# A change to a kernel

A Trainium2 kernel in raw Bass. Each change is traced through the code before it is run; then its result is given, and at the end why.

## The inputs

From the reference program:

~~~python
kernel_name = 'mk_hybrid_d1_jaxref_r8_5c95a9'
~~~

The reference program's inputs, by name, type and shape:

~~~text
L0_attn_a_x: float32 [8, 512, 128]
L0_attn_a_W_q: float32 [128, 128]
L0_attn_a_b_q: float32 [128]
L0_attn_a_W_k: float32 [128, 128]
L0_attn_a_b_k: float32 [128]
L0_attn_a_W_v: float32 [128, 128]
L0_attn_a_b_v: float32 [128]
L0_attn_a_W_o: float32 [128, 128]
L0_attn_a_b_o: float32 [128]
L0_attn_b_W_dq: float32 [64, 128]
L0_attn_b_W_uq: float32 [128, 64]
L0_attn_b_W_dkv: float32 [64, 128]
L0_attn_b_W_uk: float32 [128, 64]
L0_attn_b_W_uv: float32 [128, 64]
L0_attn_b_W_o: float32 [128, 128]
L0_ffn_scale: float32 [128]
L0_ffn_centroids: float32 [8, 128]
L0_ffn_up_w: float32 [8, 128, 512]
L0_ffn_down_w: float32 [8, 256, 128]
~~~

## The kernel

This version passes the check below. Parts that the changes do not touch are left out, as marked.

~~~python
from contextlib import ExitStack
import concourse.bass as bass
from concourse import mybir
F32, BF16, I32 = mybir.dt.float32, mybir.dt.bfloat16, mybir.dt.int32
ALU = mybir.AluOpType
ACT = mybir.ActivationFunctionType
AX = mybir.AxisListType
P = 128
LN_EPS = 1e-5
RMS_EPS = 1e-6
MASKED = -1e30
STACK = 48
# ... lines 13 to 16 left out
def hybrid_layers(nc, x_in, Wq, bq, Wk, bk, Wv, bv, Wo, bo, Wdq, Wuq, Wdkv, Wuk, Wuv, Wob, ffn_scale,
                  centroids, up_w, down_w, out):
    B, S, C = x_in.shape
    NT = S // P
    TILES = B * NT
    H = 16
    DH = C // H
    NJ = H // 2
    QUADS = H // 4
    SCALE = float(DH) ** -0.5
    L = Wdq.shape[0]
    E = centroids.shape[0]
    F = down_w.shape[1]
    FC = F // P
    SLOTS = (TILES * P + E * (P - 1)) // P
    GROUP = 3
# ... lines 33 to 35 left out
    with ExitStack() as ctx:
        def sb(name, shape, dt=F32):
            return ctx.enter_context(nc.sbuf_tensor(name, shape, dt))
        def psum(name, shape, dt=F32):
            return ctx.enter_context(nc.psum_tensor(name, shape, dt))
        def sem(name):
            return ctx.enter_context(nc.semaphore(name))
# ... lines 43 to 68 left out
        qf = sb("qf", [P, S])
        kf = sb("kf", [P, S])
        q_rest = sb("q_rest", [P, S])
        k_rest = sb("k_rest", [P, S])
        q3 = sb("q3", [P, 3, S], BF16)
        k3 = sb("k3", [P, 3, S], BF16)
        q_stack = sb("q_stack", [P, 2, NJ, S], BF16)
        k_stack = sb("k_stack", [P, 2, NJ, S], BF16)
# ... lines 77 to 94 left out
        o_T = sb("o_T", [P, 2, S])
        recip = sb("recip", [P, NT, 4])
        attn = sb("attn", [P, NT, C])
        attnT = sb("attnT", [P, S])
# ... lines 99 to 102 left out
        centT = sb("centT", [P, E])
        cent_m2T = sb("cent_m2T", [P, E])
# ... lines 105 to 110 stand in the diff
        tile_no = sb("tile_no", [P, TILES])
        token_no = sb("token_no", [P, 1])
        unused_row = sb("unused_row", [P, SLOTS])
# ... lines 114 to 117 left out
        farther = sb("farther", [P, TILES, E])
        candidate = sb("candidate", [P, TILES, E])
# ... lines 120 to 126 stand in the diff
        slots_i = sb("slots_i", [P, 2, E], I32)
        slots_of = sb("slots_of", [P, E])
# ... lines 129 to 134 left out
        token_of = sb("token_of", [P, SLOTS])
        unused = sb("unused", [P, SLOTS])
        partition_of = sb("partition_of", [P, SLOTS])
# ... lines 138 to 140 left out
        slot_hot = q_stack[:, 1].rearrange("p j s -> p (j s)")[:, 0:TILES * 3 * SLOTS].rearrange(
            "p (t n s) -> p t n s", n=3, s=SLOTS)
        slot_past = sb("slot_past", [1, SLOTS, E])
        slot_f = sb("slot_f", [1, SLOTS])
        slot_expert = sb("slot_expert", [1, SLOTS], I32)
        rows = sb("rows", [P, 2, GROUP, C])
# ... lines 147 to 155 left out
        s_ps = [psum(f"s_ps{i}", [P, S]) for i in range(3)]
# ... lines 157 to 164 left out
        bias_ready = sem("bias_ready")
        consts_ready = sem("consts_ready")
        pool_step = sem("pool_step")
        ones_ready = sem("ones_ready")
# ... lines 169 to 183 left out
        xT_ready = sem("xT_ready")
# ... lines 185 to 187 left out
        qf_ready = sem("qf_ready")
        kf_ready = sem("kf_ready")
        v_ready = sem("v_ready")
        q3_ready = sem("q3_ready")
        k3_ready = sem("k3_ready")
        q3_saved = sem("q3_saved")
# ... lines 194 to 199 stand in the diff
        maxT_full = sem("maxT_full")
        maxT_ready = sem("maxT_ready")
# ... lines 202 to 222 left out
        place_ready = sem("place_ready")
# ... lines 224 to 227 left out
        setup_step = sem("setup_step")
# ... lines 229 to 234 stand in the diff
        x_saved = sem("x_saved")
# ... lines 236 to 249 left out
        N_LOADS, N_LATE_LOADS = 6, 12
# ... lines 251 to 259 stand in the diff
        def run_slots(eng, layer, slot):
            b0 = layer * B
            for n in range(QUADS + 1):
                slot(b0 + n // QUADS, n // QUADS % 2, b0 // 2, n % QUADS)
            with eng.Fori(b0 // 2, b0 // 2 + B // 2 - 1) as i:
# ... lines 265 to 268 left out
            for n in range(QUADS * (B - 1) + 1, QUADS * (B + 1) + 1):
                slot(b0 + n // QUADS, n // QUADS % 2, b0 // 2 + n // QUADS // 2, n % QUADS)
# ... lines 271 to 278 left out
        def _(sp):
            def load(dst, src, loaded=loaded):
                sp.dma_start(dst, src).then_inc(loaded, 16)
# ... lines 282 to 304 left out
            def place_max(g, p, q):
                sp.wait_ge(max_parts_ready, 4 * g + q + 1)
                for half in range(2):
                    for part in range(MROWS):
                        row = half * 64 + STACK + part
                        dst = q_stack[row:row + 1, p, 2 * q:2 * q + 2, :]
# ... lines 311 to 317 stand in the diff
                    r = slice(64 * half, 64 * half + 64)
                    for slot, n, part, part_step in runs:
                        src = (parts[r, part:part + n, :] if part_step else
                               parts[r, part, :].unsqueeze(1).broadcast_to([64, n, S]))
                        sp.dma_start(rows[half, slot:slot + n].rearrange("s r t -> r s t"), src).then_inc(saved, 16)
# ... lines 323 to 325 left out
                save_rows(g, k3_ready, k3, k_rows, K_RUNS, k3_saved)
# ... lines 327 to 332 stand in the diff
                    for half in range(2):
                        sp.dma_start(stack[half * 64:half * 64 + STACK, p, 4 * pair:4 * pair + 4, :],
                                     rows[half].rearrange("s (d j) t -> (s d) j t", j=NJ)[:, 4 * pair:4 * pair + 4, :]
                                     ).then_inc(stacked[p][pair], 16)
            def save_x(ffn):
                for b in range(B):
                    sp.wait_ge(xs_ready, ffn * B + b + 1)
                    sp.dma_start(x_rows[b * S:(b + 1) * S, :].rearrange("(t p) c -> p t c", p=P),
                                 x_routed[:, b * NT:(b + 1) * NT, :]).then_inc(x_saved, 16)
            def load_y(ffn):
                for k in range(2):
                    sp.wait_ge(y_saved[k], 16 * GROUP * GROUPS_OF[k] * (ffn + 1))
# ... lines 345 to 348 left out
            for layer in range(2):
                if layer == 1:
                    sp.wait_ge(stacked[1][1], 64 * (B // 2))
# ... lines 352 to 355 left out
                def slot(g, p, h, q):
                    g1, p1, q1 = earlier(g, p, h, q, 1)
                    if q == 2 and within(g + 1, layer):
                        sp.wait_ge(stacked[p][1], 64 * (h + 1))
                        sp.sem_inc(sp_waited, 1)
# ... lines 361 to 364 left out
                    if q >= 2 and within(g + 1, layer):
                        if not (isinstance(g, int) and g == layer * B):
                            sp.wait_ge(st_full, 40 * g - 20 if q == 2 else 40 * g)
                            sp.sem_inc(sp_waited, 1)
# ... lines 369 to 372 left out
            with sp.Fori(0, B) as i:
                sp.wait_ge(y_added, B + i + 1)
                sp.dma_start(out[i].rearrange("(t p) c -> p t c", p=P),
                             x_sb[:, bass.ds(i * NT, NT), :]).then_inc(stored, 16)
            sp.wait_ge(stored, 16 * B)
        @block.gpsimd
        def _(pool):
            def settle():
                pool.sem_inc(pool_waited, 1)
            def step(ins, n):
                ins.then_inc(pool_step, 1)
# ... lines 384 to 389 stand in the diff
            pool.tensor_copy(ident_bf[:], ident[:]).then_inc(consts_ready, 1)
            step(pool.memset(mask2[:], 0.0), 3)
            pool.affine_select(out=mask2[:], in_=mask2[:], compare_op=ALU.is_ge, fill=MASKED, base=0,
                               pattern=[[0, 2], [-1, P]], channel_multiplier=1).then_inc(consts_ready, 1)
            step(pool.memset(mask2T[:], 0.0), 4)
            pool.affine_select(out=mask2T[:], in_=mask2T[:], compare_op=ALU.is_ge, fill=MASKED, base=0,
# ... lines 396 to 402 stand in the diff
                                                   (tile_no, [[1, TILES]], 0, 0), (token_no, [[0, 1]], 1, 1),
                                                   (unused_row, [[P, SLOTS]], TILES * P + 1, 1)):
                pool.iota(numbers[:], pattern=pattern, base=base, channel_multiplier=step_p,
# ... lines 406 to 415 stand in the diff
            pool.memset(credit[:, 1:2], 0.0).then_inc(q3_ready, 1)
            pool.memset(credit[:, 8:9], 0.0).then_inc(rstd_ready, 1)
            STEP0 = 4
            STEPS = 2 + 4
            def attention_root(layer, part):
                tiles = slice(0, NT) if part == 0 else slice(NT, TILES)
                n = 2 * layer + part + 1
                pool.wait_ge(att_mean_ready, n)
                pool.tensor_scalar(att_var_eps[:, tiles], att_mean_var[:, tiles, 1], LN_EPS, None,
                                   ALU.add).then_inc(att_root_step, 1)
# ... lines 426 to 428 left out
            def split_queries(g, base):
                pool.wait_ge(qf_ready, g + 1)
                settle()
                step(pool.tensor_tensor(out=q_rest[:], in0=qf[:], in1=q3[:, 0, :], op=ALU.subtract), base + 1)
                step(pool.tensor_copy(q3[:, 1, :], q_rest[:]), base + 2)
                pool.tensor_tensor(out=q3[:, 2, :], in0=q_rest[:], in1=q3[:, 1, :],
                                   op=ALU.subtract).then_inc(q3_ready, 1)
            def split_max(g, base, q):
# ... lines 437 to 439 left out
                pool.tensor_tensor(out=max_parts[:, q, 1, :], in0=neg_maxT[:, q, :],
                                   in1=max_parts[:, q, 0, :], op=ALU.subtract).then_inc(max_parts_ready, 1)
            def ffn_root(g, ffn):
                n = [6 * g]
                def next_reads(ins):
                    ins.then_inc(ffn_pool_step, 1)
                    n[0] = n[0] + 1
                    pool.wait_ge(ffn_pool_step, n[0])
                    settle()
                tiles = bass.ds((g - ffn * B) * NT, NT)
                half = minus_half[:, 0:NT]
                pool.wait_ge(mean_ready, g + 1)
                settle()
                next_reads(pool.tensor_scalar(rms[:, 0, :], batch_mean_var[:, :, 1], LN_EPS, None, ALU.add))
                next_reads(pool.tensor_tensor(out=rms[:, 1, :], in0=rms[:, 0, :], in1=half, op=ALU.pow))
                next_reads(pool.tensor_tensor(out=rms[:, 2, :], in0=batch_mean_var[:, :, 1], in1=rms[:, 1, :],
                                              op=ALU.mult))
                next_reads(pool.tensor_tensor(out=rms[:, 3, :], in0=rms[:, 2, :], in1=rms[:, 1, :], op=ALU.mult))
                next_reads(pool.tensor_scalar(rms[:, 4, :], rms[:, 3, :], RMS_EPS, None, ALU.add))
                next_reads(pool.tensor_tensor(out=rms[:, 5, :], in0=rms[:, 4, :], in1=half, op=ALU.pow))
# ... lines 460 to 465 stand in the diff
                    if w >= 2:
                        pool.wait_ge(rowsT_full, w0 + w - 1)
                    for j in range(GROUP):
                        n = GROUP * w + j
                        pool.indirect_dma_start(rows[:, w % 2, j, :], None, x_rows,
                                                bass.IndirectOffsetOnAxis(ap=read_row[:, n:n + 1], axis=0)
                                                ).then_inc(rows_loaded[w % 2], 16)
                def send(w):
                    pool.wait_ge(y_copied, w0 + w + 1)
                    for j in range(GROUP):
                        n = GROUP * w + j
                        pool.indirect_dma_start(y_rows, bass.IndirectOffsetOnAxis(ap=write_row[:, n:n + 1], axis=0),
# ... lines 478 to 486 left out
                        send(w - 1)
# ... lines 488 to 498 stand in the diff
                        else:
                            n = base + q - 1 + (2 if q >= 2 and within(g + 1, layer) else 0)
                        split_max(g1, n, q1)
                    if q == 1 and within(g + 1, layer):
                        split_queries(g + 1, base + 1)
# ... lines 504 to 509 stand in the diff
                return [(k, NT - 1, 0)]
# ... lines 511 to 520 left out
        def _(pe):
            def mm(o, l, r, start=True, stop=True, **kw):
                return pe.matmul(o, l, r, start=start, stop=stop, skip_group_check=True, **kw)
            pe.wait_ge(consts_ready, 7)
            mm(s_ps[0][:, 0:P], ident_bf[:], ident_bf[:]).then_inc(xT_full, 1)
            mm(s_ps[1][:, 0:P], ident_bf[:], ident_bf[:]).then_inc(pv_done, PT_BUFS)
            mm(s_ps[2][:, 0:P], ident_bf[:], ident_bf[:]).then_inc(oTT_full, OT_BUFS)
# ... lines 528 to 532 left out
            def fold():
# ... lines 534 to 538 left out
                mm(a_ps[:, 0:C], w_dq[:], w_uqT[:]).then_inc(fold_done, 1)
                mm(d_ps[:, 0:C], w_uqT[:], w_dq[:]).then_inc(fold_done, 1)
                pe.wait_ge(fold_copied, 4)
                mm(a_ps[:L, 0:C], w_uk[:], qeffT[:]).then_inc(fold_done, 1)
                mm(d_ps[:L, 0:C], w_uv[:], w_obT[:]).then_inc(fold_done, 1)
                pe.wait_ge(fold_copied, 6)
                mm(a_ps[:, 0:C], w_dkv[:], keffT[:]).then_inc(fold_done, 1)
                mm(d_ps[:, 0:C], w_dkv[:], veff[:]).then_inc(fold_done, 1)
# ... lines 547 to 549 left out
            def transpose_x(g):
                pe.wait_ge(xn_ready, g + 1)
                for t in range(NT):
# ... lines 553 to 565 stand in the diff
                        ins = mm(a_ps[:, tok(t)], ones_row[:], b_v[:, 0, :], start=False)
                ins.then_inc(v_full, 1)
            def scores(g, p, q, u):
                half, k = u % 2, u // 2
                n = 40 * g + 10 * q + u
                pe.wait_ge(s_free, S_BANKS + n if 10 * q + u == 0 else n + 1)
                ps = s_ps[(10 * q + u) % S_BANKS]
                if k < 2:
                    mm(ps[:, 3 * P:4 * P], ident_bf[:], mask2[:, 0, :], start=True, stop=False)
                elif k < 4:
                    mm(ps[:, 2 * P:4 * P], ident_bf[:], mask2[:], start=True, stop=False)
# ... lines 577 to 585 left out
            def scores_T(g, p, q, u):
                half, k = u % 2, u // 2
# ... lines 588 to 627 left out
            def transpose_attn(g):
                pe.wait_ge(attn_ready, 4 * g + 4)
                for t in range(NT):
                    ins = pe.transpose(a_ps[:, tok(t)], attn[:, t, :], ident[:, :])
                ins.then_inc(attnT_full, 1)
            def project_out(g):
                pe.wait_ge(attnT_ready, 1 + g + 1)
                for t in range(NT):
                    mm(d_ps[:, tok(t)], attnT[:, tok(t)], w_o[:], start=(t == 0), stop=False)
                    ins = mm(d_ps[:, tok(t)], ones_row[:], b_o[:], start=False)
# ... lines 638 to 647 stand in the diff
                pe.wait_ge(xs_ready, ffn * B + b + 1)
                for t in range(NT):
                    ins = pe.transpose(XT_PS[b % 2][:, tok(t)], x_routed[:, b * NT + t, :], ident[:, :])
                ins.then_inc(xsT_full, 1)
# ... lines 652 to 662 stand in the diff
                             slot_hot[:, t, 1:3, :].rearrange("p n s -> p (n s)"), start=(t == 0),
                             stop=(t == TILES - 1))
                ins.then_inc(tokens_full, 1)
            def experts(ffn):
                w0 = ffn * GROUPS
                hT_ps = (st_ps[0], st_ps[1], pv_ps)
                def transpose_rows(k, m):
                    pe.wait_ge(rows_loaded[k], 16 * GROUP * (m + 1 + GROUPS_OF[k] * ffn))
                    for j in range(GROUP):
                        ins = pe.transpose(a_ps[:, j * P:(j + 1) * P], rows[:, k, j, :], ident[:, :])
# ... lines 673 to 710 left out
                transpose_hidden(GROUPS - 1)
                down(GROUPS - 1)
# ... lines 713 to 720 stand in the diff
                def slot(g, p, h, q):
                    g1, p1, q1 = earlier(g, p, h, q, 1)
# ... lines 723 to 727 left out
                    for u in range(10):
# ... lines 729 to 736 left out
                        if q == 1 and within(g + 1, layer):
                            if u == 4:
                                pe.wait_ge(v_ready, 1 + g + 1)
                                if layer == 0 and within(g - 2, layer):
# ... lines 741 to 749 stand in the diff
                            transpose_max(g1, q1, g, q, layer)
                        if q == 0 and layer == 0 and within(g - 2, layer):
                            if u == 1:
                                pe.wait_ge(v_ready, 1 + (g if not isinstance(g, int) else min(g + 1, b0 + B)))
# ... lines 754 to 760 left out
                        if u == 6 and within(g4, layer):
# ... lines 762 to 766 left out
                                d_ps_left(g, q, layer)
# ... lines 768 to 774 stand in the diff
                route(B - 1, layer)
# ... lines 776 to 779 left out
                pe.wait_ge(place_ready, layer + 1)
# ... lines 781 to 786 stand in the diff
            act.copy(credit[0:1, 6:7], ones_row[0:1, 0:1]).then_inc(v_ready, 1)
            act.copy(credit[32:33, 4:5], ones_mat[32:33, 0:1]).then_inc(attnT_ready, 1)
            def copy_xT(g):
                act.wait_ge(xT_full, 1 + g + 1)
                act.copy(xnT[:], a_ps[:]).then_inc(xT_ready, 1)
            def scale_xT(b, ffn):
# ... lines 793 to 796 left out
                act.activation(xsT[b % 2][:], XT_PS[b % 2][:], ACT.Identity, scale=scale_col[:, 0:1])
                act.activation(xsT_sq[b % 2][:], XT_PS[b % 2][:], ACT.Square, scale=scale_col[:, 0:1]
                               ).then_inc(norm_sq_ready, 1)
            def expert_group(w):
                for j in range(GROUP):
                    act.wait_ge(up_full, GROUP * w + j + 1)
                    act.activation(gate[:, j, :], s_ps[j][:, F:2 * F], ACT.Silu).then_inc(gate_ready, 1)
            def number_partitions(ffn):
                act.wait_ge(slots_marked, ffn + 1)
                act.activation(slot_hot[:, :, 2, :], slot_hot[:, :, 0, :], ACT.Identity,
# ... lines 807 to 810 left out
                               scale=scale_col[:, 0:1]).then_inc(rowsT_ready, 1)
# ... lines 812 to 825 stand in the diff
            def copy_v(g, p):
                act.wait_ge(v_full, g + 1)
                ins = act.copy(v_ext[:, p, :, :, 0:DH], a_ps[:].rearrange("p (t h d) -> p t h d", t=NT, h=H))
# ... lines 829 to 835 left out
            def copy_oT(g, q):
# ... lines 837 to 839 left out
                act.copy(o_T[:, q % 2, :], pv_ps[:]).then_inc(oT_ready, 1)
# ... lines 841 to 849 stand in the diff
                    if within(g - 1, layer):
                        copy_oT(g - 1, q)
                    for u in range(10):
# ... lines 853 to 856 left out
                        if q == 1 and within(g + 1, layer):
# ... lines 858 to 872 stand in the diff
                number_partitions(layer)
# ... lines 874 to 880 left out
        def _(dve):
            def split_columns(dst, src):
                for half in range(2):
                    ins = dve.tensor_copy(
# ... lines 885 to 892 stand in the diff
                ins = split_columns((w_q, w_k)[n][:, 0, :], w_natural[:, n, :])
# ... lines 894 to 896 left out
            dve.tensor_copy(b_qk[:].rearrange("p n e -> p (n e)"), d_ps[:, 0:2 * E]).then_inc(bias_ready, 1)
# ... lines 898 to 928 left out
            def normalize(g, layer, tiles=range(NT)):
                if 0 in tiles:
                    dve.wait_ge(att_rstd_ready, 2 * layer + (1 if isinstance(g, int) and g == layer * B else 2))
# ... lines 932 to 938 left out
            def row_max(g, q, u):
                half, k = u % 2, u // 2
                dve.wait_ge(s_full, 40 * g + 10 * q + u + 1)
                ps = s_ps[(10 * q + u) % S_BANKS]
                out_ = neg_max[:, q, :].rearrange("p (h j t) -> p h j t", h=2, j=2)[:, half]
                if k == 4:
                    ins = dve.tensor_reduce(out_[:, :, 1], ps[:].rearrange("p (h w) -> p h w", h=2),
                                            axis=AX.X, op=ALU.max, negate=True)
                else:
                    for head, t, col in s_bank(k):
                        ins = dve.tensor_reduce(out_[:, head, t:t + 1], ps[:, col:col + (t + 1) * P],
                                                axis=AX.X, op=ALU.max, negate=True)
                ins.then_inc(s_free, 1)
# ... lines 952 to 957 stand in the diff
                dve.wait_ge(k_split_step, 2 * g + 1)
                dve.tensor_copy(k3[:, 1, :], k_rest[:]).then_inc(k_split_step, 1)
                dve.wait_ge(k_split_step, 2 * g + 2)
                dve.tensor_tensor(out=k3[:, 2, :], in0=k_rest[:], in1=k3[:, 1, :],
                                  op=ALU.subtract).then_inc(k3_ready, 1)
            def divide(g, q, layer, base):
# ... lines 964 to 967 left out
                dve.wait_ge(dve_step, base + 1)
                dve.tensor_tensor(out=attn[:, :, 32 * q:32 * q + 32].rearrange("p t (h d) -> p t h d", h=4),
                                  in0=o[:, :, :, 0:DH], in1=recip[:][:, :, :, None].broadcast_to([P, NT, 4, DH]),
                                  op=ALU.mult).then_inc(attn_ready, 1)
            CHOOSE_STEPS, PLACE_STEPS = 4, 23
            def ffn_normalize(b, ffn):
                done = ffn * B + b
                if b == 0:
                    dve.wait_ge(pv_done, PT_BUFS + QUADS * B * (ffn + 1) - 1)
# ... lines 977 to 989 left out
                dve.tensor_tensor(out=x_sb[:, b * NT:b * NT + NT, :], in0=xl[:], in1=x_sb[:, b * NT:b * NT + NT, :],
                                  op=ALU.add).then_inc(skip_added, 1)
            def choose(ffn, base):
                def next_reads(ins, n):
                    ins.then_inc(ffn_step, 1)
                    dve.wait_ge(ffn_step, base + n)
# ... lines 996 to 1008 left out
            def places(ffn, base):
                n = [base]
                def next_reads(ins):
                    ins.then_inc(ffn_step, 1)
                    n[0] += 1
                    dve.wait_ge(ffn_step, n[0])
# ... lines 1015 to 1029 left out
                while shift < E:
                    next_reads(dve.tensor_tensor(out=slots_f[:, 1 - j, E:], in0=slots_f[:, j, E:],
                                                 in1=slots_f[:, j, E - shift:2 * E - shift], op=ALU.add))
                    j, shift = 1 - j, 2 * shift
                next_reads(dve.tensor_tensor(out=base_row[:], in0=slots_f[:, j, E:], in1=slots_of[:],
                                             op=ALU.subtract))
                next_reads(dve.scalar_tensor_tensor(
                    out=place[:, 0], in0=base_row[:].unsqueeze(2).broadcast_to([P, E, TILES]), scalar=float(P),
                    in1=counts[:, k, :, PAD - 1:PAD - 1 + TILES], op0=ALU.mult, op1=ALU.add))
                next_reads(dve.tensor_tensor(out=place[:, 1], in0=s_ps[0][:, 0:E * TILES].rearrange(
                    "p (e t) -> p e t", e=E), in1=place[:, 0], op=ALU.add))
# ... lines 1041 to 1051 stand in the diff
                dve.tensor_copy(slot_of[:], place_i[:, 1])
                next_reads(dve.tensor_copy(row_of[:], place_i[:, 2]))
# ... lines 1054 to 1065 stand in the diff
                dve.wait_ge(tokens_step, 2 * ffn + 1)
                dve.scalar_tensor_tensor(out=token_of[:], in0=tile, scalar=float(P), in1=partition_of[:],
                                         op0=ALU.mult, op1=ALU.add)
                dve.scalar_tensor_tensor(out=unused[:], in0=partition_of[:], scalar=0.0, in1=unused_row[:],
                                         op0=ALU.is_equal, op1=ALU.mult).then_inc(tokens_step, 1)
                dve.wait_ge(tokens_step, 2 * ffn + 2)
                dve.tensor_scalar(read_row[:], token_of[:], -1.0, 0.0, ALU.add, ALU.max)
                dve.scalar_tensor_tensor(out=write_row[:], in0=token_of[:], scalar=-1.0, in1=unused[:],
                                         op0=ALU.add, op1=ALU.add).then_inc(tokens_ready, 1)
                assert n[0] - base == PLACE_STEPS, n[0] - base
            hT_ps = (st_ps[0], st_ps[1], pv_ps)
            def gate_hidden(w):
                for j in range(GROUP):
                    dve.wait_ge(gate_ready, GROUP * w + j + 1)
                    dve.tensor_tensor(out=hidden[:, j, :], in0=s_ps[j][:, 0:F], in1=gate[:, j, :],
                                      op=ALU.mult).then_inc(hidden_ready, 1)
# ... lines 1082 to 1107 left out
            def fold_copies():
# ... lines 1109 to 1128 left out
                dve.tensor_tensor(out=cent_sqT[:], in0=centT[:], in1=centT[:], op=ALU.mult).then_inc(fold_copied, 1)
            def add_y(b):
                dve.wait_ge(returned[b], 16)
                dve.tensor_tensor(out=x_sb[:, b * NT:(b + 1) * NT, :], in0=y_routed[:, b * NT:(b + 1) * NT, :],
                                  in1=x_sb[:, b * NT:(b + 1) * NT, :], op=ALU.add).then_inc(y_added, 1)
                dve.wait_ge(y_added, b + 1)
            def start_batch(layer, b):
                if layer == 0:
                    dve.wait_ge(loaded_x[min(b, 1)], 16 if b == 0 else 16 * (B - 1))
                else:
                    add_y(b)
                attention_means(layer, b)
# ... lines 1141 to 1149 stand in the diff
                    fold_copies()
                def slot(g, p, h, q):
                    g1, p1, q1 = earlier(g, p, h, q, 1)
                    if q == 0 and layer == 1 and within(g - 2, layer):
# ... lines 1154 to 1160 stand in the diff
                            row_max(g, q, u)
                        if u == 2 and within(g1, layer):
# ... lines 1163 to 1169 left out
                        if q == 0 and within(g - 2, layer):
                            if u == 4 and layer == 0:
                                dve.wait_ge(proj_full, g - 1)
                                dve.tensor_tensor(out=x_tile(g - 2, 0, 0, NT),
                                                  in0=d_ps[:].rearrange("p (t c) -> p t c", t=NT),
                                                  in1=x_tile(g - 2, 0, 0, NT), op=ALU.add).then_inc(x_updated, 1)
# ... lines 1176 to 1181 left out
                base = 1 + layer * (CHOOSE_STEPS + PLACE_STEPS)
# ... lines 1183 to 1185 left out
                if layer == 1:
                    for b in range(B):
                        dve.wait_ge(returned[b], 16 * 2)
                        dve.tensor_tensor(out=x_sb[:, b * NT:(b + 1) * NT, :], in0=y_routed[:, b * NT:(b + 1) * NT, :],
                                          in1=x_sb[:, b * NT:(b + 1) * NT, :], op=ALU.add).then_inc(y_added, 1)
# ... lines 1191 to 1210 left out
~~~

## The check

Each version is built for the chip and then run in the instruction-level simulator with its race detector on. The run must end, and the outputs must be finite and agree with the reference within bounds. A version can fail by a data race, a semaphore race, a deadlock, NaN or inf, wrong values, a read of memory that it has not written, or a refusal by the build. The simulator fills memory that was never written with NaN and refuses most reads of bytes that still belong to an earlier tile. The race detector takes semaphore waits and drains, with what follows from them, as order. Queue order serves between TensorE's matmuls and transposes, except in the row-tile case below; on another engine it does not order a compute instruction's write after an earlier compute instruction's read, whatever the distance. It also counts as data races, when nothing orders them, two engines on one PSUM bank and 32-partition quadrant, reads included; two matmuls from different row tiles of one tiling mode into one bank and quadrant; and two Pool instructions in which different Q7 cores both read or both write the same 16 partitions, the cores being counted from each operand's start partition. A wait on an engine's compute instruction covers its earlier compute instructions. Most reads of SBUF or PSUM bytes last written under another tensor's name are refused, padding included.

## Change 1, to the kernel above

~~~diff
--- before.py
+++ after.py
@@ -105,6 +105,8 @@
         cent_sqT = sb("cent_sqT", [P, E])
         ones_mat = sb("ones_mat", [P, P])
         before = sb("before", [P, P])
+        before_bf = sb("before_bf", [P, P], BF16)
+        ones_bf = sb("ones_bf", [P, P], BF16)
         expert_row = sb("expert_row", [P, TILES, E])
         slot_no = sb("slot_no", [P, SLOTS])
         row_no = sb("row_no", [P, P])
@@ -120,7 +122,7 @@
         chosen = sb("chosen", [P, TILES])
         xsT = (xnT, qf)
         xsT_sq = (kf, q_rest)
-        one_hot = sb("one_hot", [P, E, TILES])
+        one_hot = sb("one_hot", [P, E, TILES], BF16)
         PAD = TILES // 2
         counts = sb("counts", [P, 2, E, PAD + TILES])
         slots_f = sb("slots_f", [P, 2, 2 * E])
@@ -194,6 +196,7 @@
         k3_saved = sem("k3_saved")
         stacked = [[sem(f"stacked{i}_{pair}") for pair in range(2)] for i in range(2)]
         k_split_step = sem("k_split_step")
+        q_split_step = sem("q_split_step")
         ordered = sem("ordered")
         s_full = sem("s_full")
         s_free = sem("s_free")
@@ -229,6 +232,7 @@
         slots_marked = sem("slots_marked")
         rows_marked = sem("rows_marked")
         slots_numbered = sem("slots_numbered")
+        tiles_numbered = sem("tiles_numbered")
         tokens_full = sem("tokens_full")
         tokens_ready = sem("tokens_ready")
         tokens_step = sem("tokens_step")
@@ -251,9 +255,10 @@
         GROUPS_OF = ((GROUPS + 1) // 2, GROUPS // 2)
         XT_PS = (s_ps[0], s_ps[1])
         dist = s_ps[2][:, 0:TILES * E].rearrange("p (t e) -> p t e", e=E)
-        ROUTED_AT = {QUADS * B + 2: range(3), QUADS * B + 3: range(3, 6), QUADS * B + 4: range(6, 7)}
-        def routed_in(g, q, layer):
-            return ROUTED_AT.get(QUADS * (g - layer * B) + q, ()) if isinstance(g, int) else ()
+        NORMALIZED_AT = {QUADS * B + 2: range(3), QUADS * B + 3: range(3, 6), QUADS * B + 4: range(6, 7)}
+        TRANSPOSED_AT = {QUADS * B + 2: range(3), QUADS * B + 3: range(3, 4), QUADS * B + 4: range(4, 7)}
+        def routed_in(at, g, q, layer):
+            return at.get(QUADS * (g - layer * B) + q, ()) if isinstance(g, int) else ()
         block = ctx.enter_context(nc.Block())
         def tok(t):
             return slice(t * P, (t + 1) * P)
@@ -311,7 +316,6 @@
                         sp.dma_start(dst.rearrange("o j (t q) -> o (j t) q", q=P),
                                      max_parts[8 * half:8 * half + 8, q, part, :]
                                      ).then_inc(max_placed[q % 2], 16)
-            sp.wait_ge(ones_ready, 2)
             def save_rows(g, ready, parts, rows, runs, saved):
                 sp.wait_ge(ready, 1 + g + 1)
                 for half in range(2):
@@ -327,6 +331,8 @@
             def save_queries(g):
                 save_rows(g, q3_ready, q3, q_rows, Q_RUNS, q3_saved)
             def load_stacks(g, p, pair):
+                if isinstance(g, int) and g < 2:
+                    sp.wait_ge(ones_ready, 2 * g + 2)
                 sp.wait_ge(k3_saved, 96 * g + 96)
                 sp.wait_ge(q3_saved, 96 * g + 96)
                 for rows, stack in ((k_rows, k_stack), (q_rows, q_stack)):
@@ -384,6 +390,7 @@
                 pool.wait_ge(pool_step, n)
                 if not isinstance(n, int):
                     settle()
+            pool.memset(ones_mat[:], 1.0).then_inc(setup_step, 2)
             step(pool.memset(ident[:], 0.0), 1)
             step(pool.affine_select(out=ident[:], in_=ident[:], compare_op=ALU.not_equal, fill=1.0, base=0,
                                     pattern=[[-1, P]], channel_multiplier=1), 2)
@@ -396,7 +403,6 @@
                                pattern=[[0, 2], [1, P]], channel_multiplier=-1).then_inc(consts_ready, 1)
             pool.memset(ones_row[:], 1.0).then_inc(consts_ready, 1)
             pool.memset(minus_half[:], -0.5).then_inc(consts_ready, 1)
-            pool.memset(ones_mat[:], 1.0).then_inc(setup_step, 1)
             pool.iota(expert_row[:], pattern=[[0, TILES], [1, E]], base=0, channel_multiplier=0,
                       allow_small_or_imprecise_dtypes=True).then_inc(setup_step, 1)
             for numbers, pattern, base, step_p in ((slot_no, [[1, SLOTS]], 0, 0), (row_no, [[1, P]], 0, 0),
@@ -406,10 +412,13 @@
                           allow_small_or_imprecise_dtypes=True).then_inc(setup_step, 1)
             pool.memset(counts[:], 0.0).then_inc(setup_step, 1)
             pool.memset(slots_f[:], 0.0).then_inc(setup_step, 1)
-            pool.wait_ge(setup_step, 9)
+            pool.wait_ge(setup_step, 10)
             pool.affine_select(out=before[:], in_=ones_mat[:], compare_op=ALU.is_gt, fill=0.0, base=0,
                                pattern=[[1, P]], channel_multiplier=-1).then_inc(setup_step, 1)
-            pool.wait_ge(setup_step, 10)
+            pool.wait_ge(setup_step, 11)
+            pool.tensor_copy(before_bf[:], before[:]).then_inc(setup_step, 1)
+            pool.tensor_copy(ones_bf[:], ones_mat[:]).then_inc(setup_step, 1)
+            pool.wait_ge(setup_step, 13)
             pool.memset(v_ext[:], 0.0).then_inc(consts_ready, 1)
             pool.wait_ge(consts_ready, 6)
             pool.memset(v_ext[:, :, :, :, DH:DH + 1], 1.0).then_inc(consts_ready, 1)
@@ -460,6 +469,11 @@
                 pool.tensor_tensor(out=rstd[:, tiles], in0=rms[:, 1, :], in1=ones_mat[:, 0:NT], op=ALU.mult)
                 pool.tensor_tensor(out=both_rstd[:, tiles], in0=rms[:, 5, :], in1=rms[:, 1, :],
                                    op=ALU.mult).then_inc(rstd_ready, 1)
+            def number_tiles(ffn):
+                pool.wait_ge(slots_marked, ffn + 1)
+                pool.tensor_tensor(out=slot_hot[:, :, 1, :], in0=slot_hot[:, :, 0, :],
+                                   in1=tile_no[:].unsqueeze(2).broadcast_to([P, TILES, SLOTS]),
+                                   op=ALU.mult).then_inc(tiles_numbered, 1)
             def move_rows(ffn):
                 w0 = ffn * GROUPS
                 def fetch(w):
@@ -488,11 +502,10 @@
                 send(GROUPS - 1)
             for layer in range(2):
                 attention_root(layer, 0)
-                split_queries(layer * B, STEP0 + STEPS * layer * B)
                 attention_root(layer, 1)
                 def slot(g, p, h, q):
                     g1, p1, q1 = earlier(g, p, h, q, 1)
-                    base = STEP0 + 2 + STEPS * g
+                    base = STEP0 - 2 * layer + STEPS * g
                     if within(g1, layer):
                         if q == 0:
                             n = base - 1 if within(g, layer) else base - 1 - 2
@@ -504,6 +517,7 @@
                     if q == 0 and within(g - 2, layer):
                         ffn_root(g - 2, layer)
                 run_slots(pool, layer, slot)
+                number_tiles(layer)
                 move_rows(layer)
         def s_bank(k):
             if k < 2:
@@ -553,13 +567,13 @@
                     ins = pe.transpose(a_ps[:, tok(t)], xn[:, t, :], ident[:, :])
                 ins.then_inc(xT_full, 1)
             def project_q(g, layer):
-                pe.wait_ge(xT_ready, g + 1)
+                pe.wait_ge(kf_ready, g + 1)
                 mm(a_ps[:], w_q[:, layer, :], xnT[:]).then_inc(q_full, 1)
             def project_k(g, layer):
-                pe.wait_ge(qf_ready, g + 1)
+                pe.wait_ge(xT_ready, g + 1)
                 mm(a_ps[:], w_k[:, layer, :], xnT[:]).then_inc(k_full, 1)
             def project_v(g, layer):
-                pe.wait_ge(kf_ready, g + 1)
+                pe.wait_ge(qf_ready, g + 1)
                 for t in range(NT):
                     ins = mm(a_ps[:, tok(t)], xnT[:, tok(t)], w_v[:, layer, :], start=(t == 0), stop=(layer == 1))
                     if layer == 0:
@@ -638,10 +652,11 @@
                 ins.then_inc(proj_full, 1)
             def distances(b, ffn):
                 pe.wait_ge(norm_sq_ready, ffn * B + b + 1)
+                if b == 0:
+                    mm(dist, ones_mat[:], cent_sqT[:].unsqueeze(1).broadcast_to([P, TILES, E]), start=True, stop=False)
                 for t in range(NT):
                     o = dist[:, b * NT + t, :]
-                    mm(o, xsT[b % 2][:, tok(t)], cent_m2T[:], start=(b == 0 and t == 0), stop=False)
-                    mm(o, ones_mat[:], cent_sqT[:], start=False, stop=False)
+                    mm(o, xsT[b % 2][:, tok(t)], cent_m2T[:], start=False, stop=False)
                     ins = mm(o, xsT_sq[b % 2][:, tok(t)], ones_mat[:, 0:E], start=False)
                 ins.then_inc(dist_full, 1)
             def route(b, ffn):
@@ -652,11 +667,12 @@
                 if b > 0:
                     distances(b - 1, ffn)
             def count_tokens():
-                mm(s_ps[0][:, 0:E * TILES], before[:], one_hot[:].rearrange("p e t -> p (e t)"))
-                mm(s_ps[1][:, 0:E * TILES], ones_mat[:], one_hot[:].rearrange("p e t -> p (e t)")
+                mm(s_ps[0][:, 0:E * TILES], before_bf[:], one_hot[:].rearrange("p e t -> p (e t)"))
+                mm(s_ps[1][:, 0:E * TILES], ones_bf[:], one_hot[:].rearrange("p e t -> p (e t)")
                    ).then_inc(counts_full, 1)
             def find_tokens(ffn):
                 pe.wait_ge(slots_numbered, ffn + 1)
+                pe.wait_ge(tiles_numbered, ffn + 1)
                 pe.wait_ge(rows_marked, ffn + 1)
                 for t in range(TILES):
                     ins = mm(s_ps[0][:, 0:2 * SLOTS], row_hot[:, t, :],
@@ -713,8 +729,8 @@
             for layer in range(2):
                 b0 = layer * B
                 transpose_x(b0)
+                project_k(b0, layer)
                 project_q(b0, layer)
-                project_k(b0, layer)
                 project_v(b0, layer)
                 if layer == 0:
                     fold()
@@ -741,9 +757,9 @@
                                     pe.wait_ge(attnT_ready, g)
                                 transpose_x(g + 1)
                             if u == 6:
+                                project_k(g + 1, layer)
+                            if u == 8:
                                 project_q(g + 1, layer)
-                            if u == 8:
-                                project_k(g + 1, layer)
                         if q == 3 and u == 1 and within(g + 1, layer):
                             project_v(g + 1, layer)
                         if u == 1 and within(g1, layer):
@@ -768,7 +784,7 @@
                             transpose_o(g4, q)
                         if u in VALUES_AT and within(g3, layer):
                             weigh_values(g3, p3, q3_, VALUES_AT.index(u))
-                    for b in routed_in(g, q, layer):
+                    for b in routed_in(TRANSPOSED_AT, g, q, layer):
                         route(b, layer)
                 run_slots(pe, layer, slot)
                 pe.wait_ge(x_updated, 1 + B * (layer + 1))
@@ -781,6 +797,13 @@
                 experts(layer)
         @block.scalar
         def _(act):
+            def fill_ones(p):
+                act.wait_ge(setup_step, 2)
+                for half in range(2):
+                    rows = slice(half * 64 + 32, half * 64 + 64)
+                    act.copy(k_stack[rows, p, :, :].rearrange("r j s -> r (j s)"),
+                             ones_mat[rows, 0:1].broadcast_to([32, NJ * S])).then_inc(ones_ready, 1)
+            fill_ones(0)
             act.wait_ge(consts_ready, 7)
             act.copy(credit[0:1, 4:5], ones_row[0:1, 0:1]).then_inc(exp_done, ST_BANKS)
             act.copy(credit[0:1, 5:6], ones_row[0:1, 0:1]).then_inc(oT_ready, 1)
@@ -812,14 +835,14 @@
             def copy_q(g, layer):
                 act.wait_ge(q_full, g + 1)
                 act.wait_ge(q3_ready, g + 1)
-                if layer == 0:
-                    act.wait_ge(bias_ready, 1)
                 bias = {"bias": b_qk[:, 0, 0:1]} if layer == 0 else {}
                 act.activation(q3[:, 0, :], a_ps[:], ACT.Identity, **bias)
                 act.activation(qf[:], a_ps[:], ACT.Identity, **bias).then_inc(qf_ready, 1)
             def copy_k(g, layer):
                 act.wait_ge(k_full, g + 1)
                 act.wait_ge(k3_ready, g + 1)
+                if layer == 0:
+                    act.wait_ge(bias_ready, 1)
                 bias = {"bias": b_qk[:, 1, 0:1]} if layer == 0 else {}
                 act.activation(k3[:, 0, :], a_ps[:], ACT.Identity, **bias)
                 act.activation(kf[:], a_ps[:], ACT.Identity, **bias).then_inc(kf_ready, 1)
@@ -841,9 +864,11 @@
             for layer in range(2):
                 b0 = layer * B
                 copy_xT(b0)
+                copy_k(b0, layer)
                 copy_q(b0, layer)
-                copy_k(b0, layer)
                 copy_v(b0, 0)
+                if layer == 0:
+                    fill_ones(1)
                 def slot(g, p, h, q):
                     g2, p2, q2 = earlier(g, p, h, q, 2)
                     g3, p3, q3_ = earlier(g, p, h, q, 3)
@@ -858,15 +883,15 @@
                             if u == 5:
                                 copy_xT(g + 1)
                             if u == 7:
+                                copy_k(g + 1, layer)
+                            if u == 9:
                                 copy_q(g + 1, layer)
-                            if u == 9:
-                                copy_k(g + 1, layer)
                         if q == 3 and u == 2 and within(g + 1, layer):
                             copy_v(g + 1, 1 - p)
                         if q == 0 and u == 2 and layer == 0 and within(g - 2, layer):
                             act.wait_ge(attnT_full, g - 1)
                             act.copy(attnT[:], a_ps[:]).then_inc(attnT_ready, 1)
-                    for b in routed_in(g, q, layer):
+                    for b in routed_in(TRANSPOSED_AT, g, q, layer):
                         scale_xT(b, layer)
                 run_slots(act, layer, slot)
                 scale_xT(B - 1, layer)
@@ -885,8 +910,6 @@
                         dst[:, half * 64:half * 64 + 64].rearrange("p (d q h) -> p d q h", q=QUADS, h=2),
                         src.rearrange("p (q r h d) -> p r d q h", q=QUADS, r=2, h=2)[:, half])
                 return ins
-            for half in range(2):
-                dve.memset(k_stack[half * 64 + 32:half * 64 + 64, :, :, :], 1.0).then_inc(ones_ready, 1)
             dve.wait_ge(loaded, 16 * N_LOADS)
             for n in range(2):
                 split_columns(b_ordered[:, n, :], b_natural[:, n, :])
@@ -952,6 +975,14 @@
             def copy_maxT(g, q):
                 dve.wait_ge(maxT_full, 4 * g + q + 1)
                 dve.tensor_copy(neg_maxT[:, q, :], d_ps[0:16, 0:P]).then_inc(maxT_ready, 1)
+            def split_first_queries(layer):
+                dve.wait_ge(qf_ready, layer * B + 1)
+                dve.tensor_tensor(out=q_rest[:], in0=qf[:], in1=q3[:, 0, :], op=ALU.subtract).then_inc(q_split_step, 1)
+                dve.wait_ge(q_split_step, 2 * layer + 1)
+                dve.tensor_copy(q3[:, 1, :], q_rest[:]).then_inc(q_split_step, 1)
+                dve.wait_ge(q_split_step, 2 * layer + 2)
+                dve.tensor_tensor(out=q3[:, 2, :], in0=q_rest[:], in1=q3[:, 1, :],
+                                  op=ALU.subtract).then_inc(q3_ready, 1)
             def split_keys(g):
                 dve.wait_ge(kf_ready, g + 1)
                 dve.tensor_tensor(out=k_rest[:], in0=kf[:], in1=k3[:, 0, :], op=ALU.subtract).then_inc(k_split_step, 1)
@@ -1041,11 +1072,6 @@
                 next_reads(dve.tensor_tensor(out=place[:, 2], in0=place[:, 1], in1=one_hot[:], op=ALU.mult))
                 next_reads(dve.tensor_reduce(place_f[:], place[:, 2].rearrange("p e t -> p t e"), axis=AX.X,
                                              op=ALU.add))
-                next_reads(dve.tensor_tensor(out=slot_past[:], in0=slot_no[0:1, :].unsqueeze(2).broadcast_to([1, SLOTS, E]),
-                                             in1=slots_f[0:1, j, E:].unsqueeze(1).broadcast_to([1, SLOTS, E]),
-                                             op=ALU.is_ge))
-                next_reads(dve.tensor_reduce(slot_f[:], slot_past[:], axis=AX.X, op=ALU.add))
-                dve.tensor_scalar(slot_expert[:], slot_f[:], float(E - 1), None, ALU.min).then_inc(place_ready, 1)
                 next_reads(dve.tensor_copy(place_i[:, 0], place_f[:]))
                 dve.tensor_scalar(place_i[:, 1], place_i[:, 0], P.bit_length() - 1, None, ALU.arith_shift_right)
                 next_reads(dve.tensor_scalar(place_i[:, 2], place_i[:, 0], P - 1, None, ALU.bitwise_and))
@@ -1054,12 +1080,14 @@
                 dve.tensor_tensor(out=slot_hot[:, :, 0, :], in0=slot_no[:].unsqueeze(1).broadcast_to([P, TILES, SLOTS]),
                                   in1=slot_of[:].unsqueeze(2).broadcast_to([P, TILES, SLOTS]),
                                   op=ALU.is_equal).then_inc(slots_marked, 1)
-                dve.wait_ge(slots_marked, ffn + 1)
-                dve.tensor_tensor(out=slot_hot[:, :, 1, :], in0=slot_hot[:, :, 0, :],
-                                  in1=tile_no[:].unsqueeze(2).broadcast_to([P, TILES, SLOTS]), op=ALU.mult)
                 dve.tensor_tensor(out=row_hot, in0=row_no[:].unsqueeze(1).broadcast_to([P, TILES, P]),
                                   in1=row_of[:].unsqueeze(2).broadcast_to([P, TILES, P]),
                                   op=ALU.is_equal).then_inc(rows_marked, 1)
+                next_reads(dve.tensor_tensor(out=slot_past[:], in0=slot_no[0:1, :].unsqueeze(2).broadcast_to([1, SLOTS, E]),
+                                             in1=slots_f[0:1, j, E:].unsqueeze(1).broadcast_to([1, SLOTS, E]),
+                                             op=ALU.is_ge))
+                next_reads(dve.tensor_reduce(slot_f[:], slot_past[:], axis=AX.X, op=ALU.add))
+                dve.tensor_scalar(slot_expert[:], slot_f[:], float(E - 1), None, ALU.min).then_inc(place_ready, 1)
                 dve.wait_ge(tokens_full, ffn + 1)
                 tile, partition = s_ps[0][:, 0:SLOTS], s_ps[0][:, SLOTS:2 * SLOTS]
                 dve.tensor_copy(partition_of[:], partition).then_inc(tokens_step, 1)
@@ -1141,9 +1169,11 @@
             for layer in range(2):
                 start_batch(layer, 0)
                 normalize(layer * B, layer)
-                for b in range(1, 4):
-                    start_batch(layer, b)
+                start_batch(layer, 1)
+                start_batch(layer, 2)
                 split_keys(layer * B)
+                start_batch(layer, 3)
+                split_first_queries(layer)
                 for b in range(4, B):
                     start_batch(layer, b)
                 if layer == 0:
@@ -1154,7 +1184,7 @@
                         dve.wait_ge(attn_ready, 4 * g - 4)
                         dve.tensor_tensor(out=x_tile(g - 2, 1, 0, NT), in0=attn[:], in1=x_tile(g - 2, 1, 0, NT),
                                           op=ALU.add).then_inc(x_updated, 1)
-                    for b in routed_in(g, q, layer):
+                    for b in routed_in(NORMALIZED_AT, g, q, layer):
                         ffn_normalize(b, layer)
                     for u in range(10):
                         if within(g, layer):
~~~

### Trace

**1. Hunks in order.**
- SBUF: adds `before_bf`, `ones_bf` [128,128] BF16; `one_hot` becomes BF16.
- Semaphores: adds `q_split_step`, `tiles_numbered`.
- `ROUTED_AT` splits into `NORMALIZED_AT` (DVE) and `TRANSPOSED_AT` (PE, ACT).
- SP: the global `ones_ready` wait moves into `load_stacks` as `2 * g + 2` for g < 2.
- Pool: the `ones_mat` memset goes first and adds 2 to `setup_step`; later thresholds become 10, 11, 13; two bf16 copies are added.
- Pool: `number_tiles` is added; the first `split_queries` of each layer goes; `base` changes.
- PE: k is projected before q; `distances` uses one broadcast matmul; `count_tokens` uses bf16; `find_tokens` gains a wait.
- ACT: `fill_ones`; the `bias_ready` wait moves to `copy_k`; k is copied before q.
- DVE: the `k_stack` memset goes; `split_first_queries` is added; the `slot_past` block moves later; the slot 1 multiply goes; start order changes.

**2. Setup counts.** Is threshold 10 reached exactly? `ones_mat` gives 2, `expert_row` 1, five iotas 5, `counts` 1 and `slots_f` 1: 10. The affine_select gives 11 and the two copies 13. `before_bf` reads `before` after wait 11; `ones_bf` reads `ones_mat` after wait 10. PE waits `consts_ready` 7, whose last increments follow wait 13, so both bf16 copies are written before `count_tokens`.

Can ACT's `wait_ge(setup_step, 2)` be met by two other increments? `step(pool.memset(ident...), 1)` makes Pool wait on an instruction after the `ones_mat` memset, and that covers the memset. `expert_row` is issued later, so only the memset's own increment of 2 meets the wait. Closed.

**3. The ones rows.** `fill_ones(p)` writes rows 32–63 and 96–127 of `k_stack[:, p]`; its input starts at the same partitions, and each call adds 2 to `ones_ready`. Does a DMA into rows 32–47 race with the fill? The DMA for g=0 waits 2 and the one for g=1 waits 4. Both g are ints: `run_slots` unrolls n=0..4, so at g=0, q=2 the next batch is int 1. Later g lies behind these waits on SP. The fill of p=1 follows `copy_v(b0, 0)`, which needs only the first batch's projections, so SP at wait 4 closes no cycle. PE reads rows 48–49 after `stacked`, behind SP's wait. The choice of p in the hidden `load_stacks` calls is not printed; `stacked[p]` follows parity in the printed slots.

**4. k before q.** In the prologue `project_k` waits `xT_ready` g+1, `copy_k` gives `kf_ready`, `project_q` waits it, `copy_q` gives `qf_ready`, and `project_v` waits that. Every `a_ps` overwrite waits for the previous ACT read. In the loop PE issues k at u=6 and q at u=8, ACT copies at u=7 and u=9: the same alternation. `bias_ready` is waited in `copy_k`, ahead of `copy_q` on ACT, so q's bias is covered.

Does the earlier write of `k3[:, 0]` hit the save DMA of the previous batch? `load_stacks(g)` waits `k3_saved` 96g+96, and scores of g need `stacked` before slot q=1 of g reaches u=6. `k_full` carries this to ACT. `k3_ready` g+1 covers DVE's reads of k3 and kf.

**5. First queries on DVE.** Two engines now increment `q3_ready`. Pool's credit gives 1; ACT's `copy_q(0)` waits 1; DVE follows `qf_ready` and makes it 2; `copy_q(1)` waits 2, then Pool makes 3. At g=B, `copy_q` waits B+1, Pool's last increment, before DVE adds one. Each increment lies causally after the preceding one, so no wait can be met by another. `q_split_step` is waited at 1, 2 in layer 0 and 3, 4 in layer 1; each call gives 2.

Is `q_rest` still being read when DVE writes it? Pool's last reader carries the `q3_ready` increment ACT waits for. `q_rest` as `xsT_sq[1]` is read by PE distances, earlier on PE than the layer 1 projections whose `q_full` ACT waits for. The next Pool write waits `qf_ready`, behind DVE's `q3_ready`.

Pool step numbers: the old base was 6+6g. Two steps vanish before layer 0's slots and two more before layer 1's, giving 4+6g and 2+6g. `STEP0 - 2 * layer + STEPS * g` gives the same.

**6. Does DVE's new order block?** `split_first_queries` stands before batches 4..B-1, whose means `attention_root(layer, 1)` needs. `qf_ready` for the first batch needs `normalize` of that batch (root part 0), PE and ACT, plus `q3_ready`, already credited; not part 1. `split_keys` waits `kf_ready` from the same chain. No cycle.

**7. Routing tables.** With B=8, n=34 handles 0–2, n=35 handles 3, n=36 handles 4–6 on both PE and ACT; batch B-1 follows the slots on both. DVE normalises no later than PE transposes, and does so at slot start. Could ACT block on scale 3 while PE is in slot 36? PE routes 3 at the end of slot 35, before that. Bank reuse: route(b) overwrites `XT_PS[b % 2]` after distances(b-2) waited for ACT's `norm_sq_ready`. Closed.

**8. Distances.** The broadcast matmul has `start=True` over TILES*E columns of `s_ps[2]`, then everything adds with `start=False`. By the Trainium skill's PSUM page, the first clears the bank's bits and then sets those of all its columns, so later matmuls add. Each column receives cent_sq once, the cross term and the square once: the old sum. Both operands are F32; a zero-step moving operand is a read. Scores using `s_ps[2]` ended at n=4B-1, and `xs_ready` from DVE comes after the `row_max` reads.

**9. bf16 counting.** `before`, ones and one-hot are 0 or 1, exact in bf16, and PSUM is fp32. Both matmuls on `one_hot` now have bf16 stationary operands, so no dtype mix remains. DVE multiplies `place[:, 1]` by it into F32. The instruction that writes `one_hot` is left out.

**10. Tile numbers on Pool.** Pool waits `slots_marked`, reads slot 0, writes slot 1; ACT writes slot 2; DVE no longer touches either. All are SBUF, starting at partition 0. PE waits `slots_numbered`, `tiles_numbered` and `rows_marked`. The q_stack reuse in layer 1 comes after PE's read, which now waits Pool as well. Tile numbers up to a few dozen are exact in bf16.

**11. Moved slot_past.** `slots_f[0:1, j, E:]` is unchanged since the loop; j is not altered in printed lines. The number of `next_reads` is the same, so 23 stands. `place_ready` comes before DVE's `tokens_full` wait, so PE waiting for it before `find_tokens` would not deadlock. `place_f` is still waited before `place_i` copies it. PE's overwrite of `s_ps[0]` is behind `rows_marked`, after DVE's place reads.

**12. Space.** The two new tiles take 512 bytes per partition, while `one_hot` gives back 2·E·TILES bytes; growth is small at worst.

**13. Weighing.** No fault was found in printed lines. The riskiest new access is DVE's write of `q_rest` and `q3[:, 1]` shared with Pool, closed by `act.wait_ge(q3_ready, g + 1)` followed by `dve.wait_ge(qf_ready, layer * B + 1)`. Residual doubt lies in left-out lines: the writer of `one_hot` and the `load_stacks` calls. The forecast is that the version passes.

Verdict before the run: it passes the check (chance of passing: 84 in 100).

### Result

The version passed the check.

## Why change 1 passed

A near version failed with a data race:

~~~text
RaceCondition: Single-core race (core 0)
READ(before) without proper synchronization with prior op WRITE(before) which is Pool instruction #24, but this READ is only synchronized with Pool instructions through #23.
Prior Instruction I-712 :  PL TensorScalarAffineSelect wait:S[setup_step]>=9 out=[dt.float32@before_set:[[128, 128], [1, 128]]] in=[R[Pool_zero], dt.float32@ones_mat_set:[[128, 128], [1, 128]]] base=0 pattern=[[1, 128]] channel_multiplier=-1 compare_op=AluOpType.is_gt fill_value=nan  update:S[setup_step]++1
[cut]
~~~

From that version to this one:

~~~diff
--- before.py
+++ after.py
@@ -413,11 +413,11 @@
             pool.memset(counts[:], 0.0).then_inc(setup_step, 1)
             pool.memset(slots_f[:], 0.0).then_inc(setup_step, 1)
-            pool.wait_ge(setup_step, 9)
+            pool.wait_ge(setup_step, 10)
             pool.affine_select(out=before[:], in_=ones_mat[:], compare_op=ALU.is_gt, fill=0.0, base=0,
                                pattern=[[1, P]], channel_multiplier=-1).then_inc(setup_step, 1)
-            pool.wait_ge(setup_step, 10)
+            pool.wait_ge(setup_step, 11)
             pool.tensor_copy(before_bf[:], before[:]).then_inc(setup_step, 1)
             pool.tensor_copy(ones_bf[:], ones_mat[:]).then_inc(setup_step, 1)
-            pool.wait_ge(setup_step, 12)
+            pool.wait_ge(setup_step, 13)
             pool.memset(v_ext[:], 0.0).then_inc(consts_ready, 1)
             pool.wait_ge(consts_ready, 6)
~~~

The easiest place to break was Pool's setup count. The change makes the `ones_mat` memset add 2 to `setup_step` so that ACT's `act.wait_ge(setup_step, 2)` can mean that memset. Every later threshold must then rise by one to cover the same instructions as before. Before the affine_select the total is 2 for `ones_mat`, 1 for `expert_row`, 5 for the iotas, 1 for `counts` and 1 for `slots_f`: 10. The affine_select makes 11 and the two copies 13. This version waits at 10, 11 and 13.

The near version waited at 9, 10 and 12. Its `pool.wait_ge(setup_step, 10)` could be met by the earlier increments alone, before the affine_select finished, so `before_bf`'s copy could read `before` too early. The message says this: the write of `before` is Pool instruction #24, with `wait:S[setup_step]>=9`, and the READ "is only synchronized with Pool instructions through #23". The reading instruction is cut off; it is likely `pool.tensor_copy(before_bf[:], before[:])`. The line that keeps this version right is `pool.wait_ge(setup_step, 11)`, reachable only with the affine_select's own increment. The rule comes from the check as printed: waits and drains count as order, and queue order on Pool does not replace them.

On a chip. No chip run of this version is shown, and a pass in the simulator leaves that open.

The trace in hindsight. The forecast was right. Step 2 decided it: its counts of 10, 11 and 13 recount correctly and are exactly what the near version missed, although step 13 named the `q_rest` and `q3[:, 1]` sharing as riskiest instead. Step 3 rested on left-out `load_stacks` calls and step 9 on the left-out writer of `one_hot`. The pass settles in the simulator the doubts about those two left-out places.

To carry over. When one increment in a setup chain changes from 1 to 2, re-add the semaphore total before every later wait on it, and check that each threshold still needs the increment of the instruction whose output is read next.
